# A change to a kernel

A Trainium2 kernel in raw Bass. Each change is traced through the code before it is run; then its result is given, and at the end why.

## The inputs

From the reference program:

~~~python
kernel_name = 'mk_macaron_d1_jaxref_r4_83dea8'
~~~

The reference program's inputs, by name, type and shape:

~~~text
L0_attn_x: float32 [4, 512, 512]
L0_attn_qkv_w: float32 [16, 48]
L0_attn_conv_w0: float32 [8, 1, 3, 3]
L0_attn_conv_b0: float32 [8]
L0_attn_conv_w1: float32 [8, 1, 3, 3]
L0_attn_conv_b1: float32 [8]
L0_attn_proj_w: float32 [16, 16]
L0_attn_proj_b: float32 [16]
L0_attn_ln_w: float32 [16]
L0_attn_ln_b: float32 [16]
L0_ffn_w12: float32 [8, 512, 512]
L0_ffn_w3: float32 [8, 512, 256]
L0_ffn_router_w: float32 [8, 512]
L0_ffn_expert_bias: float32 [8]
L0_ffn_sw1: float32 [2048, 512]
L0_ffn_sw2: float32 [2048, 512]
L0_ffn_sw3: float32 [512, 2048]
~~~

## The kernel

This version passes the check below. Parts that the changes do not touch are left out, as marked.

~~~python
from contextlib import ExitStack
import concourse.bass as bass
from concourse import mybir
ALU = mybir.AluOpType
ACT = mybir.ActivationFunctionType
AX = mybir.AxisListType
F32 = mybir.dt.float32
BF16 = mybir.dt.bfloat16
I32 = mybir.dt.int32
P = 128
EPS = 1e-5
class Count:
    def __init__(self, sem):
        self.sem = sem
        self.n = 0
class Own:
    def __init__(self, eng, count):
        self.eng, self.c, self.k = eng, count, 0
# ... lines 19 to 28 left out
def macaron(nc, x, wall, rwT, ebias, qkvw, projw, projb, convw, convb, lnw, lnb, out):
    ROWS, D = x.shape
    NDC = D // P
    E = rwT.shape[1]
    NU = (wall.shape[0] - 1) // 2
    WW = wall.shape[2]
    HC = 256
    KT = HC // P
    NT = ROWS // P
    IMG = 512
    TI = IMG // P
    IMAGES = ROWS // IMG
    NB = (2 * ROWS + E * (P - 1)) // P
    C = qkvw.shape[0]
    H = C // 2
    WL = 8
    NTOK = WL * WL
    PL = NTOK * H
    HALVES = 2 * IMAGES
    AP1 = NTOK * C
    SCALE = float(H) ** -0.5
    GU = 2 * NDC * HC
    W3OFF = GU
    PASSES = ((0, 0), (0, 1), (1, 0))
# ... lines 53 to 59 stand in the diff
    xln2 = nc.dram_tensor("xln2", [ROWS, D], F32).ap()
    attd = nc.dram_tensor("attd", [ROWS, D], F32).ap()
    x2d = nc.dram_tensor("x2d", [ROWS, D], F32).ap()
# ... lines 63 to 68 stand in the diff
        def sb(name, shape, dt=F32):
            return ctx.enter_context(nc.sbuf_tensor(name, shape, dt))
        banks = [ctx.enter_context(nc.psum_tensor(f"bank{i}", [P, 512], F32)) for i in range(8)]
        psG, psU, psD, psS = banks[0], banks[1], banks[2:6], banks[6:8]
        wr = sb("wr", [P, E, 2, WW], BF16)
        wb = sb("wb", [P, 2, 2, WW], BF16)
        xT = [sb(f"xT{i}", [P, 2, NDC, IMG], BF16) for i in range(2)]
        hs = sb("hs", [P, 2, 2, IMG], BF16)
        sgh = sb("sgh", [P, 2, IMG])
        rows = sb("rows", [P, 9, D])
        R_TOK, R_TMP, R_QKV = 2 * AP1, 3 * AP1, 4 * AP1
        R_SMALL = R_QKV + 2 * 6 * PL
        region = sb("region", [P, R_SMALL + 3 * NTOK])
        WIDE = 2 * AP1
# ... lines 83 to 108 left out
        scores = sb("scores", [P, NT, E])
# ... lines 110 to 113 left out
        def S(name):
            if name not in sems:
                sems[name] = Count(ctx.enter_context(nc.semaphore(name)))
            return sems[name]
        own = {n: S(f"own_{n}") for n in ("dve", "pool")}
        class Stage:
            def __init__(self, **adds):
                self.base = {n: S(n).n for n in adds}
                self.adds = adds
            def at(self, name, k):
                return self.base[name] + k
            def end(self):
                for n, k in self.adds.items():
                    S(n).n += k
        def words(at, n, dt=F32):
            a = region[:, at:at + n]
            return a if dt == F32 else a.bitcast(dt)
        def T(q):
            return rows[:, q, :]
        def wide(at):
            return words(at, WIDE, BF16).rearrange("p (a c r) -> p a c r", a=2, c=NDC)
# ... lines 135 to 139 left out
        in_block = smalls[:, 1344:1656].bitcast(BF16).rearrange("p (t k) -> p t k", t=NT)
# ... lines 141 to 147 stand in the diff
        def image_of(u):
            return u // IMAGES, u % IMAGES
        XT = [xT[0], xT[1], wide(0), wide(WIDE), xT[0], xT[1], xT[0], wide(0)]
# ... lines 151 to 153 left out
        def chunk(s):
            return order_of(s // UNIT)[s % UNIT // KT]
        raw = [words(R_QKV + q * WW, WW) for q in range(2)]
# ... lines 157 to 218 stand in the diff
        def load_gu(e, s):
            u, m = s // UNIT, s % UNIT // KT + 2
            w = order_of(u)[m]
            if u == 1:
                e.wait_ge(S(f"split_stored{w % 2}").sem, 16 * NU // 2)
            e.wait_ge(S("h_u").sem, s + 1)
            e.dma_start(wb[:, w % 2, :, 0:GU], wsplit[w, :, :, 0:GU]).then_inc(S(f"gu_loaded{w % 2}").sem, 16)
        def load_down(e, s):
            u, m = s // UNIT, s % UNIT // KT + 2
            w = order_of(u)[m]
            e.wait_ge(S("h_d").sem, 4 * (s + 1))
            e.dma_start(wb[:, w % 2, :, GU:WW], wsplit[w, :, :, GU:WW]).then_inc(S(f"down_loaded{w % 2}").sem, 16)
# ... lines 231 to 239 left out
        class Prep:
            def __init__(self, n):
                self.n, self.f, self.i, self.tt = n, n // NT, n % NT // TI, n % TI
                self.j = n - NT
                self.q = n % 2
                self.xr = T(4 + self.q) if self.f else T(n % 4)
                self.xc = T(6 + self.q)
                self.xT32 = T(8)
                self.to = XT[IMAGES * self.f + self.i]
                self.cols = slice(self.tt * P, (self.tt + 1) * P)
            def sp_load(self, e):
                n = self.n
                if not self.f:
                    if n >= 4:
                        e.wait_ge(S("p_xc").sem, n - 3)
                    e.dma_start(self.xr, x[row_of(n), :]).then_inc(S(f"x_loaded{n % 4}").sem, 16)
                    return
                if self.tt == 0:
                    e.wait_ge(S("t_stored").sem, HALF_MOVES * (2 * self.i + 2))
                if self.j >= 2:
                    e.wait_ge(S(f"p_x2st{self.q}").sem, 16 * (self.j // 2))
                e.wait_ge(S("p_xc").sem, n - 1)
                e.dma_start(self.xr, x1d[row_of(n), :]).then_inc(S(f"p_rows{self.q}").sem, 16)
                e.wait_ge(S("side_made").sem, piece("rows", n - 2))
                e.wait_ge(S(f"p_kept{self.q}").sem, kept(n - 2))
                e.dma_start(self.xc, attd[row_of(n), :]).then_inc(S(f"p_rows{self.q}").sem, 16)
            def sp_store(self, e):
                if self.f:
                    e.wait_ge(S("p_x2").sem, self.j + 1)
                    e.dma_start(x2d[row_of(self.n), :], self.xr).then_inc(S(f"p_x2st{self.q}").sem, 16)
                e.wait_ge(S("p_xc").sem, self.n + 1)
                e.dma_start(xnd[row_of(self.n), :], self.xc).then_inc(S(f"p_kept{self.q}").sem, 16)
# ... lines 272 to 297 left out
                    e.wait_ge(S("p_lo").sem, self.n)
                if self.f and self.tt == 0 and self.i < IMAGES - 1:
                    e.wait_ge(S("h_u").sem, UNIT * (self.i + 2 + 1))
                e.activation(self.xT32, ps[:], ACT.Copy)
                e.activation(self.to[:, 0, :, self.cols], ps[:].rearrange("p (c r) -> p c r", c=NDC),
                             ACT.Copy).then_inc(S("side_read").sem, 1)
            def vec_low(self, e):
                e.wait_ge(S("side_read").sem, piece("rows", self.n))
                e.tensor_tensor(self.to[:, 1, :, self.cols], self.xT32.rearrange("p (c r) -> p c r", c=NDC),
                                self.to[:, 0, :, self.cols], ALU.subtract).then_inc(S("p_lo").sem, 1)
            def pe_logits(self, e, ps):
                e.wait_ge(S("side_read").sem, piece("rows", self.n))
# ... lines 310 to 313 left out
            def act_logits(self, e, ps):
                e.activation(scores[:, self.n % NT, :], ps[:, 0:E], ACT.Copy).then_inc(S("side_read").sem, 1)
# ... lines 316 to 321 left out
            e.tensor_scalar(mv[:, q, 1:2], mv[:, q, 1:2], EPS, None, ALU.add).then_inc(S(name).sem, 1)
# ... lines 323 to 385 stand in the diff
            for k in range(max(0, m - WAYS), m):
                e.wait_ge(S(f"c_out{k % WAYS}").sem, stored_value(k))
# ... lines 388 to 407 stand in the diff
                    for k in range(NB - 2, NB):
# ... lines 409 to 414 left out
            def sp_load(self, e):
# ... lines 416 to 421 stand in the diff
                    e.wait_ge(S("c_ln").sem, self.m + 1)
                    e.dma_start(xln2[self.rows, :], self.a).then_inc(S(f"c_out{self.q}").sem, 16)
            def vec_sum(self, e, o):
                n = self.m // WAYS + 1
                e.wait_ge(S(f"c_y{self.q}").sem, 32 * n)
                e.wait_ge(S(f"c_x{self.q}").sem, 16 * n)
                o.do(e.scalar_tensor_tensor(out=self.a, in0=self.a, scalar=coef[:, self.f, 0, self.t:self.t + 1], in1=self.r,
                                            op0=ALU.mult, op1=ALU.add))
                o.sync()
                e.scalar_tensor_tensor(out=self.r, in0=self.b, scalar=coef[:, self.f, 1, self.t:self.t + 1], in1=self.a,
                                       op0=ALU.mult, op1=ALU.add).then_inc(S("c_sum").sem, 1)
                if self.ln:
                    e.wait_ge(S("c_sum").sem, self.m + 1)
                    row_stats(e, o, self.r, 2 + self.m % 2, "c_var")
# ... lines 436 to 446 left out
        CHOSEN, WEIGHTS, PLACED = 19, 6, 41
        def advance(routing, n):
            for _ in range(n):
                next(routing)
# ... lines 451 to 457 left out
            e.activation(ranked, ps[:, 0:2 * P], ACT.Copy).then_inc(S("side_read").sem, 1)
# ... lines 459 to 481 left out
            e.wait_ge(S("side_read").sem, piece("list", f, 1))
# ... lines 483 to 487 left out
        def route(e, o, f):
            at = 0
# ... lines 490 to 552 left out
            e.wait_ge(S("side_read").sem, piece("ranks", f))
# ... lines 554 to 599 left out
                e.dma_start(bias3[q:q + 1, :], bpart[q][0:1, :]).then_inc(S("bias_moved").sem, 16)
        def attention_constants(e, o):
            w4 = projf.rearrange("p (t c) -> p t c", t=8)
            full = [P, 8, C]
# ... lines 604 to 613 left out
            e.wait_ge(S("side_read").sem, piece("bias", 0))
# ... lines 615 to 626 left out
            src = brow
            for q in range(3):
# ... lines 629 to 631 left out
                if q < 2:
# ... lines 633 to 635 left out
                    src = brest
# ... lines 637 to 649 stand in the diff
            loaded = None if n < 4 else TILE[n - 4][NORMED] + 1
            TILE.append((loaded, at, at + 1, (at + 2, 0), (at + 2, 3 if n < 4 else 4)))
# ... lines 652 to 679 stand in the diff
        def pieces_at(s, pos):
            return [(k, p[2:]) for k, p in enumerate(PIECES) if p[:2] == (s, pos)]
        def piece(kind, n, m=0):
            return PIECE_NO[kind, n, m] + 1
        def pieces_before(s):
            return sum(p[0] < s for p in PIECES)
        def lows_at(s, early):
            return [n for n, t in enumerate(TILE) if t[ROWS][0] == s and (t[ROWS][1] == 0) == early]
# ... lines 688 to 705 stand in the diff
        def works_at(h, s):
            return [w for w in WORKS if WORK_SLOT[h][w] == s]
        class Half:
            def __init__(self, h):
                self.h, self.b = h, h // 2
                q = h % 2
                at = R_QKV + q * 6 * PL
                self.qkv = words(at, 6 * PL)
                self.plane = [words(at + k * PL, PL) for k in range(6)]
                self.V, self.Q, self.K = ([self.plane[k] for k in pair] for pair in ((0, 5), (1, 3), (2, 4)))
                self.sco = words(q * AP1, AP1)
                self.s = [self.sco[:, r * PL:(r + 1) * PL] for r in range(2)]
                self.tok, self.tmp = words(R_TOK, AP1), words(R_TMP, AP1)
                self.inv = [words(R_SMALL + r * NTOK, NTOK) for r in range(2)]
                self.var = words(R_SMALL + 2 * NTOK, NTOK)
                self.sq, self.dl, self.back = (self.qkv[:, k * AP1:(k + 1) * AP1] for k in range(3))
                image = slice(self.b * IMG, (self.b + 1) * IMG)
                s0 = 8 * q
                self.img = xln2[image, :].rearrange("r c -> (r c)").rearrange(
                    "(s i g e) -> s g i e", s=16, i=WL, g=16)[s0:s0 + 8]
                self.res = attd[image, :].rearrange("r c -> (r c)").rearrange(
                    "(c s i e) -> i c s e", c=C, s=16, i=WL)[:, :, s0:s0 + 8, :]
            def sp_load(self, e):
                h = self.h
                if h < 2:
# ... lines 731 to 740 stand in the diff
            def sp_reload(self, e):
                e.wait_ge(S("side_made").sem, piece("qkv", min(self.h + 1, HALVES - 1), WL - 1))
# ... lines 743 to 745 left out
            def sp_store(self, e):
                e.wait_ge(S("side_read").sem, piece("out", self.h, 1))
                for i in range(WL):
                    e.dma_start(self.res[i], self.back[16 * i:16 * i + 16, :].rearrange("p (s e) -> p s e", s=8)
                                ).then_inc(S("t_stored").sem, 16)
# ... lines 751 to 757 left out
            def act_turn(self, e, m, ps):
                if m == 0:
# ... lines 760 to 766 stand in the diff
                e.matmul(ps[:, 0:3 * P], self.tok[:, g * P:(g + 1) * P], wqkv[:],
                         start=True, stop=True).then_inc(S("side_made").sem, 1)
            def act_qkv(self, e, g, ps):
# ... lines 770 to 772 left out
                first = self.qkv[:, 0:3 * PL].rearrange("p (a m) -> p a m", a=3)
# ... lines 774 to 777 left out
                e.activation(third[:, :, :, g], ps[:, 5 * n:6 * n].rearrange("p (j c) -> p j c", j=WL),
                             ACT.Copy).then_inc(S("side_read").sem, 1)
            def products(self, e, o, few, many):
                t = self.tmp.rearrange("p (w a b c) -> p w a b c", w=2, a=WL, b=WL)
                full = [P, 2, WL, WL, H]
# ... lines 783 to 785 left out
            def vec_work(self, e, o, kind, r, k):
                h = self.h
                two = slice(k * 2 * P // 2, (k + 1) * 2 * P // 2)
                if kind == "scores":
# ... lines 790 to 796 stand in the diff
                    o.do(e.tensor_reduce(self.s[r][:, two], self.tmp.rearrange("p (n c) -> p n c", c=H), AX.X, ALU.add))
                elif kind == "max":
# ... lines 799 to 802 left out
                    e.tensor_tensor(s3, s3, self.inv[r][:, :, None].to_broadcast([P, NTOK, WL]),
                                    ALU.subtract).then_inc(S("t_s").sem, 1)
# ... lines 805 to 858 left out
                e.activation(self.back[:, m * 512:(m + 1) * 512], ps[:], ACT.Copy).then_inc(S("side_read").sem, 1)
            def pe_proj(self, e, k, ps):
                if self.h == 0 and k == 0:
                    e.wait_ge(S("bias_moved").sem, 48)
                e.wait_ge(S("side_read").sem, piece("back", self.h, k // 2))
# ... lines 864 to 869 left out
            def act_proj(self, e, k, ps):
                two = ps[:].rearrange("p (t s c) -> p t s c", s=2, c=C)
                cols = slice(k * 2 * P, (k + 1) * 2 * P)
                e.activation(self.sq[:, cols].rearrange("p (t c) -> p t c", c=C), two[:, :, 0, :], ACT.Square)
                e.activation(self.dl[:, cols].rearrange("p (t c) -> p t c", c=C), two[:, :, 1, :],
                             ACT.Copy).then_inc(S("side_read").sem, 1)
# ... lines 876 to 880 left out
                e.wait_ge(S("side_read").sem, piece("proj", self.h, 3))
# ... lines 882 to 904 left out
                mm.then_inc(S("side_made").sem, 1)
# ... lines 906 to 923 stand in the diff
            at[0] += n
            assert at[0] <= R_SMALL
# ... lines 926 to 935 left out
        with nc.Block() as blk:
            @blk.sync
# ... lines 938 to 950 stand in the diff
                        ev.sp_store_ln(e)
                    for c in combines(s):
                        c.sp_store(e)
# ... lines 954 to 956 left out
                    for p in preps(s, NORMED):
                        p.sp_store(e)
                    if s == UNIT:
# ... lines 960 to 981 stand in the diff
                    for m in range(WAYS):
                        Combine(NT * f + m).sp_load(e)
                for s in range(START, SLOTS_ALL):
# ... lines 985 to 993 stand in the diff
                e.wait_ge(S("router_loaded").sem, 16)
                e.wait_ge(S("ident_ready").sem, 1)
                def products(ps, s, gu, name, between):
                    w, k, xt = chunk(s), s % 2, XT_READ[s // UNIT]
                    i = 0
                    for c in range(NDC):
                        if c == NDC // 2:
                            sides(s, between)
                        for wp, xp in PASSES:
                            at = gu * NDC * HC + c * HC + k * P
                            m = e.matmul(ps[:], wb[:, w % 2, wp, at:at + P], xt[:, xp, c, :],
                                         start=(i == 0), stop=(i == 3 * NDC - 1))
                            i += 1
# ... lines 1007 to 1015 stand in the diff
                        at = W3OFF + k * D
                        m = e.matmul(psD[tt][:], hs[:, s % 2, hp, tt * P:(tt + 1) * P], wb[:, w % 2, wp, at:at + D],
                                     start=(first and i == 0), stop=(last and i == 2))
                    m.then_inc(S("h_d").sem, 1)
                def down_ready(s):
                    e.wait_ge(S("h_lo").sem, s + 1)
                    if s % 2 == 0:
                        if s < UNIT:
                            e.wait_ge(S("w_low").sem, split_done("down", chunk(s)))
# ... lines 1025 to 1031 left out
                            e.wait_ge(S("side_read").sem, k - 1)
# ... lines 1033 to 1059 left out
                        e.wait_ge(S("p_lo").sem, 4 * (u + 1))
                        if u in (2, 3):
                            e.wait_ge(S("x_moved").sem, 16 * (u - 1))
                    if s % 2 == 0:
                        if s < UNIT:
                            e.wait_ge(S("w_low").sem, split_done("gu", chunk(s)))
# ... lines 1066 to 1092 left out
                def routed(f):
# ... lines 1094 to 1128 left out
                    def down_of(k):
# ... lines 1130 to 1133 left out
                        for kt in range(KT):
                            for wp, hp in PASSES:
                                at = W3OFF + kt * D
# ... lines 1137 to 1140 left out
                    e.wait_ge(S("p_slot").sem, f + 1)
# ... lines 1142 to 1148 stand in the diff
                            rows_T(k + 1)
# ... lines 1150 to 1161 left out
            def _(e):
                def load(dst, src):
                    e.dma_start(dst, src).then_inc(c_in.sem, 16)
# ... lines 1165 to 1193 left out
                            e.activation(lists[:, m, :], ps[:, 0:2 * NB], ACT.Copy).then_inc(S("side_read").sem, 1)
                        elif kind == "bias":
                            e.activation(bprod[0:1, :], ps[0:1, 0:P], ACT.Copy).then_inc(S("side_read").sem, 1)
# ... lines 1197 to 1206 left out
                def slot(s):
# ... lines 1208 to 1218 left out
                    if s >= 0:
                        e.wait_ge(S("h_mul").sem, s + 1)
                        if s >= 2:
                            e.wait_ge(S("h_d").sem, 4 * (s - 1))
                        e.activation(hs[:, s % 2, 0, :], sgh[:, s % 2, :], ACT.Copy).then_inc(S("h_hi").sem, 1)
                        if reload_after(s):
                            load_gu(e, s)
# ... lines 1226 to 1235 stand in the diff
                            Half(h).act_root(e)
# ... lines 1237 to 1240 left out
                    for f in range(2):
                        if s == SIGMOID_SLOT[f]:
                            e.wait_ge(S("side_read").sem, piece("logits", NT * (f + 1) - 1))
                            e.activation(scores[:], scores[:], ACT.Sigmoid).then_inc(S("p_sc").sem, 1)
                def routed(f):
                    def rows_hi(k):
# ... lines 1247 to 1249 left out
                        e.activation(xsT[k % 2][:, 0, :], psX[:], ACT.Copy).then_inc(S("r_hi").sem, 1)
# ... lines 1251 to 1304 left out
                        e.wait_ge(S("w_low").sem, len(SPLITS))
# ... lines 1306 to 1347 left out
            def _(e):
                o = Own(e, own["dve"])
                e.wait_ge(S("ident_ready").sem, 1)
                routing = [None, None]
                def slot(s):
# ... lines 1353 to 1356 left out
                        e.wait_ge(S("h_u").sem, s + 1)
# ... lines 1358 to 1379 left out
                    for f in range(2):
                        k = s - ROUTE_SLOT[f]
                        if k == 0:
# ... lines 1383 to 1397 stand in the diff
                            Half(h).vec_spread(e, o)
                    for h in range(HALVES):
                        for kind, r, k in works_at(h, s):
                            Half(h).vec_work(e, o, kind, r, k)
                    for h in range(HALVES):
# ... lines 1403 to 1409 stand in the diff
                                        ALU.subtract).then_inc(S("r_lo").sem, 1)
                    def hidden(k):
# ... lines 1412 to 1414 left out
                        e.tensor_tensor(hf[k % 2], psH[k % 2][:, HC:2 * HC], sg[k % 2], ALU.mult).then_inc(
                            S("r_mul").sem, 1)
                        e.wait_ge(S("r_hbh").sem, NB * f + k + 1)
                        e.tensor_tensor(hb[k % 2][:, 1, :], hf[k % 2], hb[k % 2][:, 0, :],
                                        ALU.subtract).then_inc(S("r_hbl").sem, 1)
# ... lines 1420 to 1432 left out
                for s in range(START, SLOTS_ALL):
# ... lines 1434 to 1440 stand in the diff
    import numpy as np
# ... lines 1442 to 1444 left out
    B, R, D = L0_attn_x.shape
    E = L0_ffn_w12.shape[0]
    NU = L0_ffn_sw1.shape[0] // 256
# ... lines 1448 to 1476 left out
~~~

## The check

Each version is built for the chip and then run in the instruction-level simulator with its race detector on. The run must end, and the outputs must be finite and agree with the reference within bounds. A version can fail by a data race, a semaphore race, a deadlock, NaN or inf, wrong values, a read of memory that it has not written, or a refusal by the build. The simulator fills memory that was never written with NaN and refuses most reads of bytes that still belong to an earlier tile.

## Change 1, to the kernel above

~~~diff
--- before.py
+++ after.py
@@ -53,7 +53,7 @@
     UNIT = NU * KT
     UNITS = 2 * IMAGES
     SLOTS_ALL = UNITS * UNIT
-    ROUTED_AT = (2 * UNIT, 7 * UNIT)
+    ROUTED_AT = (UNIT + 8, 7 * UNIT + 4)
     assert W3OFF + KT * D == WW and NB == 39 and UNIT == 16 and NU == E and NT == 16
     x1p = nc.dram_tensor("x1p", [ROWS, D], F32).ap()
     x1d = nc.dram_tensor("x1d", [ROWS, D], F32).ap()
@@ -63,6 +63,7 @@
     x2p = nc.dram_tensor("x2p", [ROWS, D], F32).ap()
     xnd = nc.dram_tensor("xnd", [ROWS, D], F32).ap()
     sorted_y = nc.dram_tensor("sorted_y", [NB * P, D], F32).ap()
+    xT3d = nc.dram_tensor("xT3d", [P, 2, NDC, IMG], BF16).ap()
     wsplit = nc.dram_tensor("wsplit", [NU, P, 2, WW], BF16).ap()
     ctx = ExitStack()
     with ctx:
@@ -141,7 +142,7 @@
         named = smalls[:, 1664:2288].bitcast(BF16).rearrange("p (t k) -> p t k", t=NT)
         lists = smalls[:, 2288:2444].rearrange("p (h k) -> p h k", h=2)
         blocks, row = smalls[:, 2444:2460], smalls[:, 2460:2476]
-        SCRATCH = wr[:, E - 2].rearrange("p a w -> p (a w)").bitcast(F32)
+        SCRATCH = wr[:, E - 1].rearrange("p a w -> p (a w)").bitcast(F32)
         projf, pbf, cbcol, mean8, bprod, brow, brest = (SCRATCH[:, a:a + n] for a, n in (
             (0, P), (P, P), (2 * P, 1), (2 * P + 8, 8), (3 * P, P), (D, 4 * P), (2 * D, 4 * P)))
         bpart = [SCRATCH[:, (3 + q) * D:(3 + q) * D + 2 * P].bitcast(BF16) for q in range(3)]
@@ -157,62 +158,65 @@
         SPLITS = []
         for w in range(NU):
             SPLITS += [(2 * w - 2, "gu", w), (2 * w - 1, "down", w)]
-        SPLITS += [(UNIT + 2 * ex, "expert", ex) for ex in range(E)]
+        for ex in range(E):
+            at = 2 * ex + 4 if ex < E - 1 else UNIT + 3
+            SPLITS += [(at, "gu", NU + ex), (at + 1, "down", NU + ex)]
+        SPLITS.sort(key=lambda p: p[0])
         SPLIT_NO = {(kind, n): k for k, (_, kind, n) in enumerate(SPLITS)}
         def splits_at(s):
             return [(kind, n) for at, kind, n in SPLITS if at == s]
         def split_part(kind, n):
-            if kind == "expert":
-                return wr[:, n], slice(0, WW)
-            return wb[:, n % 2], slice(0, GU) if kind == "gu" else slice(GU, WW)
+            cols = slice(0, GU) if kind == "gu" else slice(GU, WW)
+            return (wr[:, n - NU] if n >= NU else wb[:, n % 2]), cols
+        def raw_of(n):
+            if NU <= n < NU + E - 2:
+                return wr[:, n - NU + 1].rearrange("p a w -> p (a w)").bitcast(F32)
+            return raw[n % 2]
         def raw_wait(e, kind, n):
-            q = n % 2
-            if kind == "expert":
-                e.wait_ge(S(f"raw_gu_loaded{q}").sem, 16 * (NU // 2 + n // 2 + 1))
-                e.wait_ge(S(f"raw_down_loaded{q}").sem, 16 * (NU // 2 + n // 2 + 1))
+            if n >= NU:
+                e.wait_ge(S(f"expert_loaded{n - NU}").sem, 16)
             elif kind == "gu":
-                e.wait_ge(S(f"raw_gu_loaded{q}").sem, 16 * (n // 2 + 1))
+                e.wait_ge(S(f"raw_gu_loaded{n % 2}").sem, 16 * (n // 2 + 1))
             else:
-                e.wait_ge(S(f"raw_down_loaded{q}").sem, 16 * (n // 2 + 1))
+                e.wait_ge(S(f"raw_down_loaded{n % 2}").sem, 16 * (n // 2 + 1))
         def act_split(e, kind, n):
             dst, cols = split_part(kind, n)
             raw_wait(e, kind, n)
-            if kind == "gu" and n >= 2:
+            if kind == "gu" and 2 <= n < NU:
                 e.wait_ge(S("h_u").sem, 2 * n - 2)
                 e.wait_ge(S(f"split_stored{n % 2}").sem, 16 * (n // 2))
-            if kind == "down" and n >= 2:
+            if kind == "down" and 2 <= n < NU:
                 e.wait_ge(S("h_d").sem, 4 * (2 * n - 2))
-            e.activation(dst[:, 0, cols], raw[n % 2][:, cols], ACT.Copy).then_inc(S("w_high").sem, 1)
+            if kind == "gu" and NU < n < NU + E - 1:
+                e.wait_ge(S("w_low").sem, split_done("down", n - 1))
+            if kind == "gu" and n == NU + E - 1:
+                e.wait_ge(S("bias_moved").sem, 48)
+            e.activation(dst[:, 0, cols], raw_of(n)[:, cols], ACT.Copy).then_inc(S("w_high").sem, 1)
         def vec_split(e, kind, n):
             dst, cols = split_part(kind, n)
             e.wait_ge(S("w_high").sem, SPLIT_NO[kind, n] + 1)
-            e.tensor_tensor(dst[:, 1, cols], raw[n % 2][:, cols], dst[:, 0, cols], ALU.subtract).then_inc(S("w_low").sem, 1)
+            e.tensor_tensor(dst[:, 1, cols], raw_of(n)[:, cols], dst[:, 0, cols], ALU.subtract).then_inc(S("w_low").sem, 1)
         def split_done(kind, n):
             return SPLIT_NO[kind, n] + 1
-        def load_raw(e, kind, n):
+        def load_raw(e, n):
             q = n % 2
-            if kind == "expert":
-                last = ("down", NU - 2 + q) if n < 2 else ("expert", n - 2)
-                row = 2 * n + 1
-            else:
-                last = ("down", n - 2)
-                row = 2 * n
-            if kind == "expert" or n >= 2:
-                e.wait_ge(S("w_low").sem, split_done(*last))
-            src = wall[row:row + 1].rearrange("o p w -> (o p) w")
+            src = wall[2 * n if n < NU else 2 * (n - NU) + 1].rearrange("p w -> p w")
+            if 2 <= n < NU or n >= NU + E - 2:
+                e.wait_ge(S("w_low").sem, split_done("down", n - 2 if n < NU else n - E))
+            if n >= NU:
+                e.dma_start(raw_of(n), src).then_inc(S(f"expert_loaded{n - NU}").sem, 16)
+                return
             e.dma_start(raw[q][:, 0:GU], src[:, 0:GU]).then_inc(S(f"raw_gu_loaded{q}").sem, 16)
             e.dma_start(raw[q][:, GU:WW], src[:, GU:WW]).then_inc(S(f"raw_down_loaded{q}").sem, 16)
         def store_split(e, w):
             e.wait_ge(S("w_low").sem, split_done("down", w))
             e.dma_start(wsplit[w], wb[:, w % 2]).then_inc(S(f"split_stored{w % 2}").sem, 16)
         def raws_at(s):
-            if 0 <= s < UNIT and s % 2 == 0:
-                w = s // 2 + 2
-                return [("shared", w)] if w < NU else [("expert", w - NU)]
-            if UNIT <= s < 2 * UNIT - 2 and s % 2 == 1:
-                n = (s - UNIT) // 2 + 2
-                return [("expert", n)] if n < E else []
-            return []
+            if s % 2 == 0 and 0 <= s < 2 * (NU - 2):
+                return [s // 2 + 2]
+            if s % 2 == 1 and 0 < s < 2 * (E - 2):
+                return [NU + s // 2]
+            return [NU + E - 2] if s == 2 * NU - 4 else [NU + E - 1] if s == 2 * NU - 2 else []
         def chunk_loaded(u, m):
             w = order_of(u)[m]
             return w % 2, 16 * (3 * (u - 1) + (m - 2) // 2 + 1)
@@ -323,63 +327,73 @@
         def pool_root(e, q, var, root, n):
             e.wait_ge(S(var).sem, n + 1)
             e.tensor_tensor(rstd[:, q, :], mv[:, q, 1:2], nhalf[:], ALU.pow).then_inc(S(root).sem, 1)
-        EV_STORED = [16, 32, 64, 96, 112, 128, 144, 160]
+        EVACS = [(UNIT, 0, x, x1p, False), (ROUTED_AT[0], 1, x, x1p, False), (2 * UNIT, 1, x1p, x1d, True),
+                 (3 * UNIT, 2, x1p, x1d, True), (4 * UNIT, 3, x1p, x1d, True), (5 * UNIT, 0, x2d, x2p, False),
+                 (6 * UNIT, 1, x2d, x2p, False), (7 * UNIT, 2, x2d, x2p, False), (ROUTED_AT[1], 3, x2d, x2p, False),
+                 (8 * UNIT, 3, None, out, False)]
+        EV_AT = [ev[0] for ev in EVACS]
+        EV_STORED = [16 * (v + 1 + sum(ev[4] for ev in EVACS[:v + 1])) for v in range(len(EVACS))]
+        EV_LOAD = [at - 5 for at in EV_AT]
+        EV_LOAD[1], EV_LOAD[2], EV_LOAD[8] = EV_AT[1] - 4, EV_AT[2] - 2, EV_AT[8] - 3
+        LAST = len(EVACS) - 1
         class Evac:
-            def __init__(self, u):
-                self.u = u
-                self.f, self.i = image_of(u)
-                self.ln = self.f == 0 and self.i >= 2
-                if self.f == 0:
-                    self.src, self.dst = (x, x1p) if self.i < 2 else (x1p, x1d)
-                else:
-                    self.src, self.dst = (x2d, x2p) if self.i < 3 else (x2p, out)
+            def __init__(self, v):
+                self.v = v
+                self.end, self.i, self.src, self.dst, self.ln = EVACS[v]
+                self.k = sum(ev[4] for ev in EVACS[:v])
+            def tile(self, tt):
+                return T((5, 8, 2, 6)[tt] if self.v == LAST else tt)
             def rows(self, tt):
                 return slice(self.i * IMG + tt * P, self.i * IMG + (tt + 1) * P)
             def sp_load(self, e):
-                u = self.u
-                if u == 0:
+                v = self.v
+                if v == 0:
                     e.wait_ge(S("p_xc").sem, NT)
-                elif u == 2 or u == 7:
-                    combined(e, NT if u == 2 else 2 * NT)
+                elif v in (2, 3):
+                    combined(e, NT // 2 * (v - 1))
                 else:
-                    evacuated(e, u - 1)
+                    evacuated(e, v - 1)
                 for tt in range(TI):
                     e.dma_start(T(tt), self.src[self.rows(tt), :]).then_inc(S(f"ev_x{tt}").sem, 16)
             def vec_sum(self, e, o):
-                u = self.u
+                v = self.v
                 for tt in range(TI):
-                    e.wait_ge(S(f"ev_x{tt}").sem, 16 * (u + 1))
-                    e.wait_ge(S("h_d").sem, 4 * (UNIT * (u + 1) - 1) + tt + 1)
-                    e.scalar_tensor_tensor(out=T(tt), in0=psD[tt][:], scalar=0.5, in1=T(tt), op0=ALU.mult,
+                    t = self.tile(tt)
+                    if v == LAST:
+                        e.wait_ge(S("c_sum").sem, 2 * NT - TI + tt + 1)
+                    else:
+                        e.wait_ge(S(f"ev_x{tt}").sem, 16 * (v + 1))
+                    e.wait_ge(S("h_d").sem, 4 * (self.end - 1) + tt + 1)
+                    e.scalar_tensor_tensor(out=t, in0=psD[tt][:], scalar=0.5, in1=t, op0=ALU.mult,
                                            op1=ALU.add).then_inc(S("ev").sem, 1)
                 if self.ln:
                     for tt in range(TI):
-                        e.wait_ge(S("ev").sem, 4 * u + tt + 1)
+                        e.wait_ge(S("ev").sem, 4 * v + tt + 1)
                         row_stats(e, o, T(tt), 4 + tt, "ev_var")
             def pool_rstd(self, e):
                 for tt in range(TI):
-                    pool_root(e, 4 + tt, "ev_var", "ev_rstd", 4 * (self.i - 2) + tt)
+                    pool_root(e, 4 + tt, "ev_var", "ev_rstd", 4 * self.k + tt)
             def vec_norm(self, e):
                 for tt in range(TI):
-                    e.wait_ge(S("ev_rstd").sem, 4 * (self.i - 2) + tt + 1)
-                    e.wait_ge(S(f"ev_stored{tt}").sem, EV_STORED[self.u] - 16)
+                    e.wait_ge(S("ev_rstd").sem, 4 * self.k + tt + 1)
+                    e.wait_ge(S(f"ev_stored{tt}").sem, EV_STORED[self.v] - 16)
                     e.tensor_scalar(T(tt), T(tt), mv[:, 4 + tt, 0:1], rstd[:, 4 + tt, :], ALU.subtract,
                                     ALU.mult).then_inc(S("ev_ln").sem, 1)
             def sp_store(self, e):
                 for tt in range(TI):
-                    e.wait_ge(S("ev").sem, 4 * self.u + tt + 1)
-                    e.dma_start(self.dst[self.rows(tt), :], T(tt)).then_inc(S(f"ev_stored{tt}").sem, 16)
+                    e.wait_ge(S("ev").sem, 4 * self.v + tt + 1)
+                    e.dma_start(self.dst[self.rows(tt), :], self.tile(tt)).then_inc(S(f"ev_stored{tt}").sem, 16)
             def sp_store_ln(self, e):
                 for tt in range(TI):
-                    e.wait_ge(S("ev_ln").sem, 4 * (self.i - 2) + tt + 1)
+                    e.wait_ge(S("ev_ln").sem, 4 * self.k + tt + 1)
                     e.dma_start(xln2[self.rows(tt), :], T(tt)).then_inc(S(f"ev_stored{tt}").sem, 16)
-        def evacuated(e, u):
+        def evacuated(e, v):
             for tt in range(TI):
-                e.wait_ge(S(f"ev_stored{tt}").sem, EV_STORED[u])
+                e.wait_ge(S(f"ev_stored{tt}").sem, EV_STORED[v])
         WAYS = 3
-        COMBINE_ORDER = [list(range(NT)), list(range(12, NT)) + list(range(12))]
+        KEPT = 2 * NT - TI
         def combine_stores(m):
-            return 2 if m < 8 else 1
+            return 2 if m < TI else 1 if m < KEPT else 0
         def stored_value(m):
             return 16 * sum(combine_stores(k) for k in range(m % WAYS, m + 1, WAYS))
         def combined(e, m):
@@ -388,20 +402,26 @@
         class Combine:
             def __init__(self, m):
                 self.m, self.f, self.q = m, m // NT, m % WAYS
-                self.t = COMBINE_ORDER[self.f][m % NT]
+                self.t = m % NT
                 self.i = self.t // TI
-                self.ln = m < 8
+                self.ln = m < TI
                 self.a, self.b, self.r = (T(3 * self.q + k) for k in range(3))
+                if m == 2 * NT - 1:
+                    self.r = T(6)
                 if self.f == 0:
-                    self.src, self.dst = (x1p, x1d) if self.i < 2 else (x, x1p)
+                    self.src, self.dst = ((x1p, x1d), (x1p, x1p), (x, x1p), (x, x1p))[self.i]
                 else:
-                    self.src, self.dst = (x2p, out) if self.i < 3 else (x2d, x2p)
+                    self.src, self.dst = (x2p, out)
                 self.rows = slice(self.t * P, (self.t + 1) * P)
             def free(self, e):
                 if self.m % NT < WAYS:
-                    evacuated(e, 6 if self.f else 1)
+                    evacuated(e, 8 if self.f else 1)
                     e.wait_ge(S("p_slot").sem, self.f + 1)
+                elif self.m == 2 * NT - 1:
+                    e.wait_ge(S("c_sum").sem, 2 * NT - 2)
                 else:
+                    if self.f == 0 and 8 <= self.m < 8 + WAYS:
+                        evacuated(e, 2)
                     e.wait_ge(S(f"c_out{self.q}").sem, stored_value(self.m - WAYS))
             def pool_gather(self, e):
                 if self.m % NT == 0:
@@ -416,6 +436,8 @@
                 self.free(e)
                 e.dma_start(self.r, self.src[self.rows, :]).then_inc(S(f"c_x{self.q}").sem, 16)
             def sp_store(self, e):
+                if self.m >= KEPT:
+                    return
                 e.wait_ge(S("c_sum").sem, self.m + 1)
                 e.dma_start(self.dst[self.rows, :], self.r).then_inc(S(f"c_out{self.q}").sem, 16)
                 if self.ln:
@@ -637,13 +659,13 @@
             e.engine_nop().then_inc(S("bias_parts").sem, 1)
             yield
         HALF_MOVES = 16 * 8
-        BIAS_SLOT, BIAS_STEPS = UNIT + 3, (3, 3, 2, 2, 2, 2, 2, 2)
+        BIAS_SLOT, BIAS_STEPS = UNIT - 2, (5, 5, 4, 4)
         CONST_SLOT = 2
         LOADED, STATS, NORMED, ROWS, LOGITS = range(5)
-        D_SLOT = [ROUTED_AT[0] + 4 + 15 * h // 2 for h in range(HALVES)]
+        D_SLOT = [ROUTED_AT[0] + 5 + 35 * h // 4 for h in range(HALVES)]
         B_SLOT = D_SLOT[1:] + [D_SLOT[-1] + 8]
-        NORM_SLOT = [b + 2 for b in B_SLOT[:-1]] + [B_SLOT[-1] + 1]
-        OUT_AT = [((n + 1, 0), (n + 1, 2)) for n in NORM_SLOT]
+        NORM_SLOT = [b + 2 for b in B_SLOT[:-1]] + [B_SLOT[-1] + 2]
+        OUT_AT = [((n + 1, 4), (n + 1, 5)) for n in NORM_SLOT]
         TILE = []
         for n in range(NT):
             at = n - 7 if n < 4 else n - 4
@@ -652,28 +674,28 @@
         for i in range(IMAGES):
             ready = OUT_AT[2 * i + 1][1][0] + 1
             if i < IMAGES - 1:
-                for at in (ready + 1, ready + 2, ready + 4, ready + 5):
-                    TILE.append((max(at - 1, ready) if at > ready + 2 else ready, at, at + 1, (at + 2, 0), (at + 2, 4)))
+                for k, at in enumerate((ready + 1, ready + 2, ready + 4, ready + 5)):
+                    TILE.append((at - 1 if k else ready, at, at + 1, (at + 2, 0), (at + 2, 4)))
             else:
-                for at in (ready, ready + 1):
-                    TILE.append((at, at, at, (at + 1, 0), (at + 1, 1)))
-                    TILE.append((at, at, at, (at + 1, 2), (at + 1, 4)))
+                for at in (ready + 1, ready + 2):
+                    TILE.append((at - 1, at, at, (at + 1, 1), (at + 1, 3)))
+                    TILE.append((at - 1, at, at, (at + 1, 2), (at + 1, 5)))
         START = TILE[0][STATS]
-        SIGMOID_SLOT = [TILE[NT * f + NT - 1][LOGITS][0] + (f == 0) for f in range(2)]
+        SIGMOID_SLOT = [TILE[NT * f + NT - 1][LOGITS][0] for f in range(2)]
         ROUTE_SLOT = [s + 1 for s in SIGMOID_SLOT]
-        LIST_SLOT = [s + 3 for s in ROUTE_SLOT]
-        assert LIST_SLOT[1] + 3 < ROUTED_AT[1]
+        LIST_SLOT = [s + 4 for s in ROUTE_SLOT]
+        assert all(LIST_SLOT[f] + 3 < ROUTED_AT[f] for f in range(2))
         PIECES = [t[ROWS] + ("rows", n, 0) for n, t in enumerate(TILE)]
         PIECES += [t[LOGITS] + ("logits", n, 0) for n, t in enumerate(TILE)]
-        PIECES += [(ROUTE_SLOT[f] + 1, 1 if f else 3, "ranks", f, 0) for f in range(2)]
-        PIECES += [(LIST_SLOT[f] + 1 + k, 1, "list", f, k) for f in range(2) for k in range(2)]
+        PIECES += [(ROUTE_SLOT[f] + 1, 3, "ranks", f, 0) for f in range(2)]
+        PIECES += [(LIST_SLOT[f] + 1 + k, 4, "list", f, k) for f in range(2) for k in range(2)]
         PIECES += [(BIAS_SLOT - 1, 5, "bias", 0, 0)]
         for h in range(HALVES):
             d, b, end = D_SLOT[h], B_SLOT[h], h == HALVES - 1
             PIECES += [(d - 2, m, "turn", h, m) for m in range(2)]
             PIECES += [(d - 2, 2 + g, "qkv", h, g) if g < 4 else (d - 1, g - 4, "qkv", h, g) for g in range(WL)]
-            PIECES += [(b, m if end else 3 + 2 * m, "back", h, m) for m in range(2)]
-            PIECES += [(b, 2 + k, "proj", h, k) if end else (b + 1, (0, 1, 3, 4)[k], "proj", h, k) for k in range(4)]
+            PIECES += [(b, 4 + m, "back", h, m) for m in range(2)]
+            PIECES += [(b + 1, (0, 1, 3, 4)[k], "proj", h, k) for k in range(4)]
             PIECES += [OUT_AT[h][m] + ("out", h, m) for m in range(2)]
         PIECES.sort(key=lambda p: p[:2])
         PIECE_NO = {p[2:]: k for k, p in enumerate(PIECES)}
@@ -688,18 +710,29 @@
         WORKS = [("scores", 0, x) for x in range(4)] + [("max", 0, 0)] + [("scores", 1, x) for x in range(4)] + [
             ("max", 1, 0), ("sums", 0, 0)] + [("values", 0, x) for x in range(4)] + [("sums", 1, 0)] + [
             ("values", 1, x) for x in range(4)] + [("merge", 0, 0)]
-        SHARE = {"scores": 2.5, "values": 2.5, "max": 1.5, "sums": 1.2, "merge": 2.8}
-        NORM_SHARE = 5.0
+        SHARE = {"scores": 2.5, "values": 2.6, "max": 1.5, "sums": 1.3, "merge": 2.8}
+        PE_SHARE = {"rows": 0.7, "logits": 0.6, "turn": 0.7, "qkv": 0.65, "back": 0.7, "proj": 1.2, "out": 0.7}
+        def spare(h, s):
+            left = 7.5 - 0.8 + sum(PE_SHARE.get(p[2], 1.0) for p in PIECES if p[0] == s)
+            left -= sum(2.2 * (t[STATS] == s) + 0.6 * (t[NORMED] == s) + 0.7 * (t[ROWS][0] == s) for t in TILE)
+            left -= 5.5 * (s in NORM_SLOT) + 2.8 * (s in EV_AT)
+            left -= sum((1.5 + 2.0 * (m < TI)) * (at == s) for m, at in enumerate(COMBINE_SLOT))
+            return max(left, 0.5)
+        COMBINE_SLOT = [ROUTED_AT[0] + 2 * (m // 3) + m % 3 // 2 for m in range(8)]
+        COMBINE_SLOT += [2 * UNIT + 3 + 2 * (m // 3) + m % 3 // 2 for m in range(8)]
+        COMBINE_SLOT += [ROUTED_AT[1] + 2 * (m // 3) + m % 3 // 2 for m in range(NT)]
         WORK_SLOT = []
-        for d, b in zip(D_SLOT, B_SLOT):
-            full = (sum(SHARE[w[0]] for w in WORKS) + NORM_SHARE) / (b - d)
-            at, used = d, 0.0
+        for h, (d, b) in enumerate(zip(D_SLOT, B_SLOT)):
+            left = [spare(h, s) for s in range(d, b)]
+            rate = sum(left) / sum(SHARE[w[0]] for w in WORKS)
+            at, room, done = d, left[0], 0.0
             WORK_SLOT.append({})
             for w in WORKS:
-                if used + SHARE[w[0]] / 2 > full and at < b - 1:
-                    at, used = at + 1, used - full
-                    used += NORM_SHARE if at == d + 2 else 0
-                used += SHARE[w[0]]
+                cost = SHARE[w[0]] * rate
+                while done + cost / 2 > room and at < b - 1:
+                    at += 1
+                    room += left[at - d]
+                done += cost
                 WORK_SLOT[-1][w] = at
         EXP_SLOT = [[at["max", r, 0] + 1 for r in range(2)] for at in WORK_SLOT]
         CONV_SLOT = EXP_SLOT
@@ -731,10 +764,10 @@
                     e.wait_ge(S("x_moved").sem, 16)
                 else:
                     e.wait_ge(S("side_made").sem, piece("out", h - 2, 1))
-                if h < 4:
+                if h < 2:
                     combined(e, 2 * h + 2)
                 else:
-                    evacuated(e, self.b)
+                    evacuated(e, self.b + 1)
                 for s in range(8):
                     e.dma_start(self.sco[16 * s:16 * s + 16, :].rearrange("p (i e) -> p i e", i=WL),
                                 self.img[s]).then_inc(S("t_x").sem, 16)
@@ -760,7 +793,7 @@
                     if self.h >= 2:
                         e.wait_ge(S("t_out").sem, self.h - 1)
                     elif self.h == 0:
-                        e.wait_ge(S("x_moved").sem, 32)
+                        e.wait_ge(S("x3_kept").sem, 16)
                 e.activation(self.tok[:, m * 512:(m + 1) * 512], ps[:], ACT.Copy).then_inc(S("side_read").sem, 1)
             def pe_qkv(self, e, g, ps):
                 e.wait_ge(S("side_read").sem, piece("turn", self.h, g // 4))
@@ -790,7 +823,7 @@
                     if r == 0 and k == 0:
                         e.wait_ge(S("side_read").sem, piece("qkv", h, WL - 1))
                         if h == 0:
-                            e.wait_ge(S("x_moved").sem, 32)
+                            e.wait_ge(S("x3_kept").sem, 16)
                     q = self.Q[r][:, two].rearrange("p (w a c) -> p w a c", w=2, a=WL)[:, :, :, None, :]
                     kk = self.K[r][:, two].rearrange("p (w b c) -> p w b c", w=2, b=WL)[:, :, None, :, :]
                     self.products(e, o, q, kk)
@@ -906,18 +939,14 @@
             def act_out(self, e, m, ps):
                 dst = self.back.rearrange("p (g j) -> p j g", j=WL)[:, 4 * m:4 * m + 4, :]
                 e.activation(dst, ps[:].rearrange("p (j g) -> p j g", j=4), ACT.Copy).then_inc(S("side_read").sem, 1)
-        COMBINE_SLOT = []
-        for base in ROUTED_AT:
-            COMBINE_SLOT += [base + 2 * (m // 3) + (m % 3) // 2 for m in range(NT)]
         def preps(s, stage):
             return [Prep(n) for n in range(2 * NT) if TILE[n][stage] == s]
         def combines(s):
             return [Combine(m) for m in range(2 * NT) if COMBINE_SLOT[m] == s]
         def evac_after(s):
-            return [Evac(s // UNIT - 1)] if s > 0 and s % UNIT == 0 and s not in ROUTED_AT else []
+            return [Evac(v) for v, at in enumerate(EV_AT) if at == s and s not in ROUTED_AT]
         def evac_ln_at(s):
-            u = s // UNIT - 1
-            return [Evac(u)] if s % UNIT == 1 and u in (2, 3) else []
+            return [Evac(v) for v, at in enumerate(EV_AT) if at + 1 == s and EVACS[v][4]]
         at = [R_QKV]
         def take(n, dt=F32):
             a = words(at[0], n, dt)
@@ -938,13 +967,14 @@
             def _(e):
                 for n in range(4):
                     Prep(n).sp_load(e)
-                load_raw(e, "shared", 0)
-                load_raw(e, "shared", 1)
+                load_raw(e, 0)
+                load_raw(e, 1)
                 def slot(s):
                     for p in preps(s, LOADED):
                         p.sp_load(e)
-                    if s >= 0 and s % UNIT == 11:
-                        Evac(s // UNIT).sp_load(e)
+                    for v in range(LAST):
+                        if s == EV_LOAD[v]:
+                            Evac(v).sp_load(e)
                     for ev in evac_after(s):
                         ev.sp_store(e)
                     for ev in evac_ln_at(s):
@@ -960,22 +990,24 @@
                         e.wait_ge(S("p_lo").sem, NT)
                         e.wait_ge(S("h_u").sem, UNIT)
                         e.dma_start(xT[0][:], wide(0)).then_inc(S("x_moved").sem, 16)
+                        e.dma_start(xT3d, wide(WIDE)).then_inc(S("x3_kept").sem, 16)
+                    if s == 2 * UNIT + 1:
+                        e.wait_ge(S("x3_kept").sem, 16)
+                        e.wait_ge(S("h_u").sem, 2 * UNIT)
+                        e.dma_start(xT[1][:], xT3d).then_inc(S("x_moved").sem, 16)
                     if 0 <= s < UNIT and s % 2 == 0:
                         store_split(e, s // 2)
-                    for kind, n in raws_at(s):
-                        load_raw(e, kind, n)
+                    for n in raws_at(s):
+                        load_raw(e, n)
                     for h in range(HALVES):
-                        if s == D_SLOT[h] - 3:
+                        if s == D_SLOT[h] - (3 if h < 1 else 4):
                             Half(h).sp_load(e)
                         if s == B_SLOT[h]:
                             Half(h).sp_reload(e)
                         if s == OUT_AT[h][1][0]:
                             Half(h).sp_store(e)
                 def routed(f):
-                    Evac(6 if f else 1).sp_store(e)
-                    if f == 0:
-                        e.wait_ge(S("h_u").sem, 2 * UNIT)
-                        e.dma_start(xT[1][:], wide(WIDE)).then_inc(S("x_moved").sem, 16)
+                    Evac(8 if f else 1).sp_store(e)
                     for k in range(NB):
                         e.wait_ge(S("r_yo").sem, NB * f + k + 1)
                         e.dma_start(sorted_y[k * P:(k + 1) * P, :], yo[k % 2]).then_inc(S(f"y_stored{k % 2}").sem, 16)
@@ -985,9 +1017,9 @@
                     if s in ROUTED_AT:
                         routed(ROUTED_AT.index(s))
                     slot(s)
-                Evac(UNITS - 1).sp_store(e)
-                evacuated(e, UNITS - 1)
-                combined(e, 2 * NT)
+                Evac(LAST).sp_store(e)
+                evacuated(e, LAST)
+                combined(e, KEPT)
             @blk.tensor
             def _(e):
                 expert = {}
@@ -1007,9 +1039,9 @@
                     m.then_inc(S(name).sem, 1)
                 def down(s, tt):
                     w, k = chunk(s), s % 2
-                    first, last = s % UNIT == 0, s % UNIT == UNIT - 1
+                    first, last = s == 0 or s in EV_AT, s + 1 in EV_AT
                     if first and s:
-                        e.wait_ge(S("ev").sem, 4 * (s // UNIT - 1) + tt + 1)
+                        e.wait_ge(S("ev").sem, 4 * EV_AT.index(s) + tt + 1)
                     if s in ROUTED_AT and tt >= 2:
                         e.wait_ge(S("r_yo").sem, NB * (ROUTED_AT.index(s) + 1))
                     for i, (wp, hp) in enumerate(PASSES):
@@ -1142,7 +1174,7 @@
                     e.wait_ge(S("w_low").sem, len(SPLITS))
                     e.wait_ge(S("side_read").sem, pieces_before(ROUTED_AT[f]))
                     e.wait_ge(S("h_mul").sem, ROUTED_AT[f])
-                    e.wait_ge(S("ev").sem, 4 * (6 if f else 1) + 4)
+                    e.wait_ge(S("ev").sem, 4 * (8 if f else 1) + 4)
                     rows_T(0)
                     for k in range(NB):
                         if k + 1 < NB:
@@ -1226,10 +1258,8 @@
                     for kind, n in splits_at(s):
                         act_split(e, kind, n)
                     const_load(s - CONST_SLOT)
-                    if s == BIAS_SLOT + 8:
+                    if s == BIAS_SLOT + len(BIAS_STEPS):
                         bias_move(e)
-                    if s == UNIT + 2 * (E - 2) - 1:
-                        e.wait_ge(S("bias_moved").sem, 48)
                     sides(s, 4)
                     for h in range(HALVES):
                         if s == NORM_SLOT[h]:
@@ -1383,15 +1413,15 @@
                             if f == 0:
                                 e.wait_ge(c_in.sem, CONSTS)
                             routing[f] = route(e, o, f)
-                        if 0 <= k <= 2:
-                            advance(routing[f], (CHOSEN, WEIGHTS + PLACED // 3, PLACED - PLACED // 3)[k])
+                        if 0 <= k <= 3:
+                            advance(routing[f], (CHOSEN, WEIGHTS, PLACED // 2, PLACED - PLACED // 2)[k])
                         if 0 <= s - LIST_SLOT[f] <= 1:
                             vec_list(e, o, f, s - LIST_SLOT[f])
-                        if s == LIST_SLOT[f] + 2:
+                        if s == LIST_SLOT[f] + 3:
                             vec_idx(e, o, f)
                     if s == BIAS_SLOT:
                         routing.append(attention_constants(e, o))
-                    if BIAS_SLOT <= s < BIAS_SLOT + 8:
+                    if BIAS_SLOT <= s < BIAS_SLOT + len(BIAS_STEPS):
                         advance(routing[2], BIAS_STEPS[s - BIAS_SLOT])
                     for h in range(HALVES):
                         if s == NORM_SLOT[h]:
@@ -1403,7 +1433,7 @@
                         if s == NORM_SLOT[h]:
                             Half(h).vec_finish(e, o)
                 def routed(f):
-                    Evac(6 if f else 1).vec_sum(e, o)
+                    Evac(8 if f else 1).vec_sum(e, o)
                     def rows_lo(k):
                         e.wait_ge(S("r_hi").sem, NB * f + k + 1)
                         e.tensor_tensor(xsT[k % 2][:, 1, :], psX[:], xsT[k % 2][:, 0, :],
@@ -1434,7 +1464,7 @@
                     if s in ROUTED_AT:
                         routed(ROUTED_AT.index(s))
                     slot(s)
-                Evac(UNITS - 1).vec_sum(e, o)
+                Evac(LAST).vec_sum(e, o)
 def kernel(L0_attn_x, L0_attn_qkv_w, L0_attn_conv_w0, L0_attn_conv_b0, L0_attn_conv_w1, L0_attn_conv_b1, L0_attn_proj_w,
            L0_attn_proj_b, L0_attn_ln_w, L0_attn_ln_b, L0_ffn_w12, L0_ffn_w3, L0_ffn_router_w, L0_ffn_expert_bias,
            L0_ffn_sw1, L0_ffn_sw2, L0_ffn_sw3):
~~~

### Trace

1. The hunks in order.
- `ROUTED_AT` becomes (24, 116), since `UNIT` is 16.
- DRAM `xT3d` is added. `SCRATCH` moves from `wr[:, 6]` to `wr[:, 7]`.
- Splits: experts are split in two parts, raw fp32 goes into `wr` slots 1..6, and `expert_loaded*` is new.
- `Evac` is indexed by `EVACS` (ten entries), with new `EV_STORED` and `EV_LOAD`. `Combine` gets `KEPT`, `T(6)` and new sources.
- Slot tables change: BIAS, D, B, NORM, OUT, TILE, ROUTE, LIST, PIECES, WORK and COMBINE.
- `Half` waits change, with `x3_kept` new. SP, PE, ACT and DVE loops follow the new tables.

2. Splits. Shared w is split at slots 2w-2 and 2w-1. Expert ex is split at 2ex+4 and 2ex+5 for ex 0..6 (4..17), and ex 7 at 19 and 20. Does a split overwrite a raw buffer still being read? Expert n's raw is `wr[:, n - NU + 1]`. Destination `wr[:, n - NU]` held expert n-1's raw, and `NU < n < NU + E - 1` waits for `split_done("down", n - 1)`. `w_low` comes after the DVE read, and that read comes after ACT's through `w_high`. Closed for n = 9..14.

3. For n = 14 and 15 the raw is `raw[0]` and `raw[1]`, and `n - E` names shared 6 and 7, their last users. Loads are issued at slots 12 and 14, after splits due at 11 and 13. `wr[:, 7]` is written at 19 after `bias_moved` 48, and the move is issued by ACT at 14+4 = 18. The earlier slot precedes, so there is no cycle. Whether something else lives in `wr[:, 7]` is in omitted lines.

4. `BIAS_STEPS` sums to 5+5+4+4 = 18, as did 3+3+2*6. Route advances 19+6+20+21 = 66, as did 19+19+28. List pieces at 19 and 20 follow `vec_list` at 18 and 19, and `vec_idx` is at 21. The assert gives 21 < 24 and 113 < 116.

5. Evacuations. `EV_AT` = 16, 24, 32, 48, 64, 80, 96, 112, 116, 128. `EV_STORED` = 16, 32, 64, 96, 128, 144, 160, 176, 192, 208. For `down` at s = 24, the index is 1, the wait is `ev` 4+tt+1, and `start` is set again. s = 23 has `last`. The accumulation groups match.

6. Is image 1 summed twice or lost? Evac 1 writes x + half the sum to x1p. Combines 4..7 go x1p to x1p. Evac 2 loads after `combined(e, 8)` and writes x1d. Every term appears once.

7. The final tiles: m = 28, 29, 30 have r = T5, T8, T2, and m = 31 uses T6. That was a of m = 29, and the wait `c_sum` 30 covers its read. `tile(tt)` = (5, 8, 2, 6) agrees, and `combined(e, KEPT)` waits only for stored ones.

8. Combine 8..10 now wait `evacuated(e, 2)`, whose load SP issues at slot 30. The SP lines that issue loads for m >= 3 are left out. If they followed m-3 (slot 27), SP would block. Undecided here, and not used.

9. `xT3d`: SP stores `wide(WIDE)` at slot 16 after `p_lo` 16, and reloads at slot 33 after `x3_kept` 16 and `h_u` 32. Can `x_moved` 16 be met by the second copy? `Half(0).sp_load` on SP at slot 26 waits for `x_moved` 16 before the second is issued. Tok and tmp writers wait for `x3_kept`. Closed.

10. Half slots: D = 29, 37, 46, 55, 64, 72, 81, 90; B = 37, 46, 55, 64, 72, 81, 90, 98; NORM = B+2; OUT = 40, 49, 58, 67, 75, 84, 93, 101. Loads at D-4 for h = 2..7 are 42, 51, 60, 68, 77, 86, after outs at 40, 49, 58, 67, 75, 84. `evacuated(e, self.b + 1)` names evacs 2, 3, 4. Closed.

11. TILE for the second pass. Images 0..2: ready r = 50, 68, 85. Tiles are loaded at r, r+1, r+3, r+4 and normed at r+2, r+3, r+5, r+6. The third load (r+3) follows the first norm (r+2), and the fourth (r+4) follows the second (r+3).

12. Image 3: ready = 101+1 = 102. The loop `for at in (ready + 1, ready + 2)` appends `(at - 1, at, at, ...)`. Tiles 28 and 29 have LOADED 102, NORMED 103. Tiles 30 and 31 have LOADED 103, NORMED 104. So the load of tile 30 shares slot 103 with the norm of tile 28. Does SP's order inside the slot allow it?

13. SP's `slot(s)` begins with `for p in preps(s, LOADED): p.sp_load(e)`. Only much later come `for p in preps(s, NORMED)` and `p.sp_store(e)`. Tile 30 has f = 1, j = 14, q = 0. Its `sp_load` runs `e.wait_ge(S(f"p_x2st{self.q}").sem, 16 * (self.j // 2))`, that is `p_x2st0` >= 112.

14. Who increments `p_x2st0`? Only `sp_store`, 16 each for even j. Before slot 103, j = 0, 2, 4, 6, 8, 10 have stored: 96. The seventh is j = 12, tile 28, whose `sp_store` stands after this wait in the same SP stream at slot 103. The count can never pass 96 while SP stands at the wait.

15. Could the old table do the same? It had tiles 28 and 29 at (ready, ready, ready) and 30 and 31 at ready+1, so tile 28's store was issued in the slot before. The earlier load of tile 30 is what the change makes. Can tile 28's own store come another way? It is a DMA issued by SP after `p_x2`, and no other printed line issues it. The wait is on SP itself, so timing of DVE or ACT does not help. The load of `xc` with `kept(n - 2)` would want the same `sp_store` too.

16. The other engines then stop. Tile 30 is never loaded, its rows never come, unit 7's `p_lo` is not met, and SP never drains.

17. Ranking: the SP self-wait at slot 103 is certain on every schedule. The unseen combine loads of step 8 and the contents of `wr[:, 7]` remain open, and the first of them would end the same way. The traced weight, evacuation and `xT3d` paths hold. The forecast is a hang: SP waits for 112 on `p_x2st0` with 96 reached.

Verdict before the run: it deadlocks (chance of passing: 3 in 100).

### Result

The version failed with a data race.

~~~text
RaceCondition: Single-core race (core 0)
WRITE(rows) without proper synchronization with prior op READ(rows) which is PE instruction #5390, but this WRITE is only synchronized with PE instructions through #5389.
Prior Instruction I-10755 :  PE Matmult wait:S[side_read]>=205 out=[dt.float32@bank6_set:[[512, 128], [1, 8]]] in=[dt.float32@rw_set:[[32, 128], [1, 8]], dt.float32@rows_set+4096:[[4608, 128], [1, 128]]] start_tensor_calc=True stop_tensor_calc=False tile_size=(128, 128) tile_position=(0, 0) 
Current Instruction I-18311 : ACT Activation wait:S[p_lo]>=29 out=[dt.float32@rows_set+4096:[[4608, 128], [1, 512]]] in=[dt.float32@bank7_set:[[512, 128], [1, 512]], 0, 1, 0] func=ActivationFunctionType.Copy 
~~~

## Trying a fix

Offset 4096 in a 4608-wide row is `T(8)`, the one `xT32`. ACT's `p_lo` 29 makes the write tile 29's rows. Ten of the 215 pieces follow rows 28, so PE's `side_read` 205 is logits 28. The new positions, rows 28 at 1, rows 29 at 2, logits 28 at 3, let ACT overwrite `T(8)` with no wait on that read. Each tile's logits must precede the next rows; positions 0, 1, 2, 4 do this and keep `vec_low` 28 early. Steps 12 to 14 remain true: tile 30's load must move to slot 104, after tile 28's store. `Evac` 8 also loads `x2d` of image 3, while no printed SP wait names the counts of the stores of tiles 30 and 31; likely it needs `p_x2st0` and `p_x2st1` at 128.

~~~diff
--- before.py
+++ after.py
@@ -354,4 +354,7 @@
                 else:
                     evacuated(e, v - 1)
+                if v == 8:
+                    for q in range(2):
+                        e.wait_ge(S(f"p_x2st{q}").sem, 16 * (NT // 2))
                 for tt in range(TI):
                     e.dma_start(T(tt), self.src[self.rows(tt), :]).then_inc(S(f"ev_x{tt}").sem, 16)
@@ -679,6 +682,7 @@
             else:
                 for at in (ready + 1, ready + 2):
-                    TILE.append((at - 1, at, at, (at + 1, 1), (at + 1, 3)))
-                    TILE.append((at - 1, at, at, (at + 1, 2), (at + 1, 5)))
+                    load_at = ready if at == ready + 1 else at
+                    TILE.append((load_at, at, at, (at + 1, 0), (at + 1, 1)))
+                    TILE.append((load_at, at, at, (at + 1, 2), (at + 1, 4)))
         START = TILE[0][STATS]
         SIGMOID_SLOT = [TILE[NT * f + NT - 1][LOGITS][0] for f in range(2)]
~~~

ACT cannot copy rows 29 before PE signals them, and that now follows logits 28. SP issues tile 28's store in slot 103, so the 112 on `p_x2st0` can be met in slot 104. Both `x2d` counts end at 128, with the last stores issued in slot 104, before the load at 113. Piece totals are unchanged. The order within a slot matches the passing kernel; the remaining risk is a fault after slot 104, in the second routed pass or the kept final tiles. Chance of passing: 72 in 100.

The patched version passed the check.

The pass confirms that logits 28 now precede rows 29 and that the schedule ends; the patched version was not run on a chip. The order cures the fault and gives up the change's new positions for image 3 and one slot of early load for tiles 30 and 31. The wait in `Evac` 8 is not proven: "it needs `p_x2st0` and `p_x2st1` at 128" holds only if no left-out wait already covers those stores. The cure also rests on left-out lines: ACT's wait for the rows piece and the loop that issues the pieces in the order of `PIECES` are not printed. The message, which orders the write after PE only through the instruction just before the read, fits them.

## Why change 1 failed

A reader is safe from an overwrite only if the write is ordered after that read, here by a wait or by a chain of waits and one engine's order. `p_lo` covers `vec_low`, a DVE reader. The PE reader is covered by the wait for the next rows piece only when the logits piece comes earlier in `PIECES`. The old table's order gave that.

The rule comes from the message and the code. A chip could be harmed too: the engines are independent and the Trainium skill calls unsynced access a real hazard, so tile 28's logits could be computed from tile 29's rows (not run).

The trace in hindsight. Step 12 quoted the changed `TILE.append` tuples but used only LOADED and NORMED. It never sorted the positions of slot 104, nor asked who still reads the single `T(8)` when rows 29 is copied. The printed `self.xT32 = T(8)`, the `p_lo` wait and `PIECES.sort` would have shown it.

Steps 13 and 14 recount correctly, but no run showed that hang. The patched version does not have it, since tile 30's load now stands in slot 104, after tile 28's store.

Step 17 ranked the faults wrongly when it forecast the hang as the result. Tiles 28 and 29 were loaded at slot 102, before SP blocks, so ACT and PE could reach slot 104 and the race. The stop that step 16 describes does not keep them from getting that far first.

To carry over. When a change reorders pieces that share one scratch buffer, write out the sorted order and check that every reader of one tile, on each engine, is ordered before the next tile's write. A wait that covers one reader need not cover another.
